# A change to a kernel

A Trainium2 kernel in raw Bass. Each change is traced through the code before it is run; then its result is given, and at the end why.

## The inputs

From the reference program:

~~~python
kernel_name = 'mk_seq_preln_d4_jaxref_r8_f404c4'
~~~

The reference program's inputs, by name, type and shape:

~~~text
L0_attn_x: float32 [8, 512, 128]
L0_attn_Wq: float32 [128, 128]
L0_attn_gq: float32 [128]
L0_attn_bq: float32 [128]
L0_attn_Wk: float32 [128, 128]
L0_attn_gk: float32 [128]
L0_attn_bk: float32 [128]
L0_attn_Wv: float32 [128, 128]
L0_attn_gv: float32 [128]
L0_attn_bv: float32 [128]
L0_attn_Wp: float32 [128, 128]
L0_attn_bp: float32 [128]
L0_ffn_Wm: float32 [128, 128]
L0_ffn_bm: float32 [128]
L0_ffn_expert_emb: float32 [16, 16]
L0_ffn_W1: float32 [16, 16, 64]
L0_ffn_b1: float32 [16, 64]
L0_ffn_W2: float32 [16, 64, 16]
L0_ffn_b2: float32 [16, 16]
L0_ffn_Wo: float32 [128, 128]
L0_ffn_bo: float32 [128]
L1_attn_w_qkv: float32 [384, 128]
L1_attn_w_out: float32 [128, 128]
L1_ffn_index_b: int32 [256]
L1_ffn_index_t: int32 [256]
L1_ffn_sw1: float32 [64, 128]
L1_ffn_sb1: float32 [64]
L1_ffn_sw2: float32 [64, 128]
L1_ffn_sb2: float32 [64]
L1_ffn_sw3: float32 [128, 64]
L1_ffn_sb3: float32 [128]
L1_ffn_s_ln_g: float32 [64]
L1_ffn_s_ln_b: float32 [64]
L1_ffn_sg_w: float32 [1, 128]
L1_ffn_sg_b: float32 [1]
L1_ffn_eg_w: float32 [8, 128]
L1_ffn_eg_b: float32 [8]
L1_ffn_exp_bias: float32 [8]
L1_ffn_ew1: float32 [8, 64, 128]
L1_ffn_eb1: float32 [8, 64]
L1_ffn_ew2: float32 [8, 64, 128]
L1_ffn_eb2: float32 [8, 64]
L1_ffn_ew3: float32 [8, 128, 64]
L1_ffn_eb3: float32 [8, 128]
L1_ffn_sel_ln_g: float32 [64]
L1_ffn_sel_ln_b: float32 [64]
L2_attn_q_w: float32 [16, 64, 128]
L2_attn_q_b: float32 [16, 1, 64]
L2_attn_k_w: float32 [16, 64, 128]
L2_attn_k_b: float32 [16, 1, 64]
L2_attn_v_w: float32 [16, 64, 128]
L2_attn_v_b: float32 [16, 1, 64]
L2_attn_l_w: float32 [128, 1024]
L2_attn_l_b: float32 [1, 128]
L2_ffn_expert_weights: float32 [1024, 2]
L2_ffn_expert_indices: int32 [1024, 2]
L2_ffn_w1_A: float32 [512, 128]
L2_ffn_w1_B: float32 [512, 512]
L2_ffn_w2_A: float32 [512, 512]
L2_ffn_w2_B: float32 [512, 128]
L3_attn_W1: float32 [128, 128]
L3_attn_W2: float32 [128, 128]
L3_attn_bias: float32 [128]
L3_attn_embeddings_table: float32 [21, 128]
L3_ffn_w_gate: float32 [352, 128]
L3_ffn_w_up: float32 [352, 128]
L3_ffn_w_down: float32 [128, 352]
~~~

## The kernel

This version passes the check below. Parts that the changes do not touch are left out, as marked.

~~~python
from contextlib import ExitStack
from itertools import chain
import numpy as np
import concourse.bass as bass
from concourse import mybir
ALU = mybir.AluOpType
ACT = mybir.ActivationFunctionType
F32 = mybir.dt.float32
BF16 = mybir.dt.bfloat16
F16 = mybir.dt.float16
I32 = mybir.dt.int32
AX = mybir.AxisListType.X
NB = 8
EPS = 1e-5
LAST = 8
# ... lines 16 to 72 left out
class Queue:
    def __init__(self, name):
        self.name, self.items, self.marked = name, [], set()
    def __call__(self, fn, *waits):
        self.items.append((_flat(waits), fn(LATER)))
# ... lines 78 to 81 left out
def _flat(x):
    out = []
    for w in x:
# ... lines 85 to 88 left out
        else:
            out.append(w)
    return out
def build(nc, A, out):
    ctx = ExitStack()
    with ctx:
        V, S, G, P, Y = (Queue(n) for n in ("vector", "scalar", "gpsimd", "tensor", "sync"))
# ... lines 96 to 104 left out
        def barrier():
            last = [(q, len(q.items) - 1) for q in (V, S, G, P) if q.items]
            for q in queues:
                q.items.append((list(last), None))
        X = sb("X", [128, 32, 128])
# ... lines 110 to 118 left out
        bank_free = [[] for _ in range(8)]
        turn = [0]
        def bank():
            b = turn[0] % 8
            turn[0] += 1
# ... lines 124 to 135 left out
        a_x = [arrivals(f"a_x{b}") for b in range(NB)]
# ... lines 137 to 145 left out
        for b in range(NB):
            xtok.append(dma(Y, X[:, 4 * b:4 * b + 4, :], xv[:, 4 * b:4 * b + 4, :], a_x[b]))
# ... lines 148 to 158 left out
        rstd, rows, normed, place = {}, {}, {}, {}
        def ln1(b, ready=None):
            i0 = 4 * b
            ts = [V(lambda e: e.bn_stats(st[:, i, :], X[:, i, :]), ready) for i in range(i0, i0 + 4)]
            tm = [V(lambda e: e.bn_aggr(mv[:, i, :], st[:, i, :]), t) for i, t in zip(range(i0, i0 + 4), ts)]
            tv = V(lambda e: e.tensor_scalar(rs[:, i0:i0 + 4], mv[:, i0:i0 + 4, 1], EPS, None, ALU.add), tm)
            rstd[b] = G(lambda e: e.tensor_tensor(rs[:, i0:i0 + 4], rs[:, i0:i0 + 4], C("mhalf")[:, 0:4], ALU.pow), tv, ctok)
# ... lines 166 to 170 left out
        def ln_turn(b, dst=None, evac=None, waits=None, parts=False):
# ... lines 172 to 174 left out
            if parts:
# ... lines 176 to 179 left out
                normed[b] = (rows[b], t2)
# ... lines 181 to 187 left out
            normed[b] = (rows[b], te)
# ... lines 189 to 195 left out
        def ln(b, ready=None):
            ln1(b, ready)
            ln2(b)
            return normed[b]
# ... lines 200 to 202 left out
        def add_rows(b, k, tok, *waits):
            v = X[:, 4 * b:4 * b + 4, :]
            t = V(lambda e: e.tensor_tensor(v, v, ps[:, k, :].rearrange("p (a c) -> p a c", a=4), ALU.add), tok, *waits)
            rel(k, t)
            return t
# ... lines 208 to 219 left out
        skip7 = lambda: plain_bank() if turn[0] % 8 != 7 else (plain_bank(), plain_bank())[1]
        def steps(gen, n):
            for _ in range(n):
                next(gen, None)
        def start_ln(b, ready, waits, parts=False):
            ln1(b, ready)
# ... lines 226 to 230 left out
        class Mixture:
# ... lines 232 to 263 left out
            def batch(self, b, ready=None, waits=None):
                i, tok = b % 2, self.tok
                hT, tp, tr, R = self.hT[i], self.tp[i], self.tr, self.R[i]
                if b < 2:
                    ln1(b, ready)
# ... lines 269 to 275 left out
                tx, te = normed[b]
# ... lines 277 to 347 left out
                if b + 1 < NB and b > 0:
                    ln1(b + 1)
                yield
        def phase0(mix):
            with ExitStack() as c2:
# ... lines 353 to 361 left out
                ln1(0, xtok[0])
                ln2(0)
                ln1(1, xtok[1])
                for b in range(NB):
                    tx, te = normed[b]
                    th = []
                    for w in range(3):
# ... lines 369 to 371 left out
                        th.append(S(lambda e: e.copy(h, ps[:, k, :]), t))
                        rel(k, th[-1])
                    if b + 1 < NB:
                        ln2(b + 1)
                    if b + 2 < NB:
                        ln1(b + 2, xtok[b + 2])
                    for w in range(3):
                        h = H[w][:, 512 * b:512 * b + 512]
                        last_bn.append(V(lambda e: e.bn_stats(bst[:, w, 6 * b:6 * b + 6], h), th[w]))
                    tb.append(bias_rows(b, Wt(0, "bp"), [tx, wtok[0]]))
# ... lines 382 to 395 left out
                for _ in mix.weights():
# ... lines 397 to 429 left out
                def s3(b):
# ... lines 431 to 436 left out
                    evac["x", b] = add_rows(b, k, t, tb[b])
                side = []
                def s4(b):
                    if b == 0:
                        nonlocal_bank[0] = skip7
                        side.append(mix.batch(0, evac["x", 0], normed[0][1]))
                    steps(side[0], 4)
                pipe(NB, [s0, s1, s2, s3, s4])
                for _ in side[0]:
# ... lines 446 to 448 left out
        def phase1(mix):
            load_w(2)
            with ExitStack() as c2:
# ... lines 452 to 493 left out
                def comb(b, hp, half, gs, hh, cs):
# ... lines 495 to 513 left out
                    pend.append((b, hp, half, hh, q, tv))
                pend = []
                def reduce_pending(keep):
                    while len(pend) > keep:
                        b, hp, half, hh, q, tv = pend.pop(0)
# ... lines 519 to 528 left out
                def finish(b):
# ... lines 530 to 533 left out
                    return add_rows(b, 7, ty, tok["bias", b])
                nonlocal_bank[0] = lambda: 7
                NGR = 8 * NB
# ... lines 537 to 542 left out
                for n in range(NGR):
# ... lines 544 to 546 left out
                    for c in range(4):
                        if n + 1 < NGR:
                            b1, hp1, half1 = split(n + 1)
                            made[n + 1].append(mm1(b1, hp1, 4 * half1 + c))
# ... lines 551 to 554 left out
                    if n % 8 == 5:
                        for _ in todo:
# ... lines 557 to 559 left out
                        todo = mix.batch(b + 2) if b + 2 < NB else start_ln(0, done[0], normed[0][1]) if b == NB - 1 else iter(())
                    if half == 1 and n + 3 < NGR:
                        b2, hp2, _ = split(n + 3)
                        gate_load(b2, hp2)
                for _ in todo:
                    pass
                reduce_pending(0)
                finish(NB - 1)
                nonlocal_bank[0] = None
                barrier()
        def layer0():
            with ExitStack() as c2:
                mix = Mixture(c2)
                phase0(mix)
                if LAST > 1:
                    phase1(mix)
        def phase2(rt):
            load_w(3)
            with ExitStack() as c2:
# ... lines 579 to 592 left out
                ln1(1)
                ln_rows(1)
                ln1(2)
                def s0(b):
                    i = b % 2
                    tx, te = normed[b]
# ... lines 599 to 604 left out
                    if b + 1 < NB:
                        ln_turn(b + 1)
                    sides = []
                    for x, d, k, t0, use in ((tk[i], pk[i], kk, tkk, ("kvm", b - 2)), (tq[i], pq[b % 4], kq, t, ("num", b - 4))):
# ... lines 609 to 611 left out
                        sides.append([S(lambda e: e.activation(x[:, :], x[:, :], ACT.Exp, scale=-1.0), ta), tb])
# ... lines 613 to 617 left out
                def feature(b):
                    i = b % 2
                    if b + 2 < NB:
# ... lines 621 to 623 left out
                    if b + 3 < NB:
                        ln1(b + 3)
# ... lines 626 to 667 left out
                def s4(b):
# ... lines 669 to 673 left out
                    tok["x", b] = add_rows(b, k, t)
                def s5(b):
                    ln1(b, tok["x", b])
# ... lines 677 to 682 left out
                for _ in rt.setup():
                    pass
                pipe(NB, [s0, feature, s1, s2, s3, s4, s5, s6, s7])
# ... lines 686 to 688 left out
        class Routing:
# ... lines 690 to 718 left out
            def rows(self, b):
                ln_rows(b, normed[b][1])
                self.bias[b] = bias_rows(b, Wt(3, "sb3"), [rows[b], wtok[3]])
                self.to = []
                for j in range(4):
                    i = 4 * b + j
                    self.to.append(V(lambda e: e.tensor_scalar(self.one[i % 8][:, :], self.idf[:, :], C("tokid")[:, i:i + 1], None, ALU.is_equal),
# ... lines 726 to 735 left out
        class Scaled:
# ... lines 737 to 751 left out
            def scales(self, sq):
# ... lines 753 to 756 left out
                for c, (wn, bn) in enumerate((("qw", "qb"), ("kw", "kb"), ("vw", None))):
# ... lines 758 to 760 left out
                    for _ in range(4):
                        yield
                    ta = []
                    for a in range(2):
                        k = bank()
                        t2 = mm(k, ps[:, k, :], on[:, :], sq[:, 512 * a:512 * a + 512], waits=[t0, self.ton])
                        ta.append(V(lambda e: e.tensor_reduce(nrm[:, c, a:a + 1], ps[:, k, :], AX, ALU.max), t2))
# ... lines 768 to 781 left out
                    tn.append(V(lambda e: e.tensor_scalar(nb[:, c:c + 1], src, 2.0, 2.0 ** -80, ALU.mult, ALU.max), ta))
# ... lines 783 to 794 left out
                for c, bn in enumerate(("qb", "kb")):
                    self.tw.append(V(lambda e: e.tensor_scalar(qkb[:, c, :], w(bn), nb[:, c:c + 1], None, ALU.mult), tnb, wtok[4]))
# ... lines 797 to 805 left out
                self.tw.append(V(lambda e: e.tensor_copy(src[5][1], sq[:, 0:512]), t))
                yield
        def phase3(rt, pre):
            load_w(4)
            with ExitStack() as c2:
# ... lines 811 to 824 left out
                def src(n):
                    return (xm, 0, 2, rt.txm) if n == 0 else (xT, 512 * (n - 1), 4, normed[n - 1][1])
# ... lines 827 to 869 left out
                def s3(n):
# ... lines 871 to 876 left out
                    if n:
                        tok["x", n - 1] = add_rows(n - 1, k, t, rt.bias[n - 1])
# ... lines 879 to 886 left out
                def back(b):
# ... lines 888 to 893 left out
                    tok["x2", b] = add_rows(b, k, t, tok["x", b])
# ... lines 895 to 908 left out
                def experts():
                    th = []
                    for m in range(2):
# ... lines 912 to 919 left out
                        th.append(t2)
# ... lines 921 to 984 left out
                def difference():
# ... lines 986 to 992 left out
                    for m in range(2):
# ... lines 994 to 998 left out
                        tz.append(t2)
                        yield
                    td = []
                    for m in range(2):
# ... lines 1003 to 1008 left out
                        td.append(V(lambda e: e.tensor_scalar(dif[m][:, :], dif[m][:, :], rt.mult[:, m:m + 1], None, ALU.mult), t2, rt.tmul))
# ... lines 1010 to 1018 left out
                for n in range(NB + 4):
                    for k, s in ((2, scaled), (1, gated), (1, s1), (3, s3), (2, s2), (0, s0)):
                        if 0 <= n - k <= NB:
# ... lines 1022 to 1029 left out
                    if n == 3:
                        for _ in chain(ch, ex):
                            pass
                    while n >= 5 and done < min(NB, n - 3) and ("x", done) in tok:
                        for _ in df:
# ... lines 1035 to 1039 left out
                        if done + 1 < NB:
                            places(done + 1)
                    steps(nl, 1)
                while done < NB:
# ... lines 1044 to 1046 left out
                    if done + 1 < NB:
                        places(done + 1)
                for _ in chain(nx, nl):
                    pass
                barrier()
        def phase4(low, pre):
            with ExitStack() as c2:
# ... lines 1054 to 1076 left out
                NHP = NB * 8
                PARTS = ((0, 0), (1, 0), (0, 1))
                def vproj(b, j):
                    k = bank2()
                    for c in range(2):
                        for o, (p, q) in enumerate(PARTS):
                            t = P(lambda e: e.matmul(ps[:, k + c, :], halves(b)[p][:, 128 * j:128 * j + 128],
                                                     part("vw", q, slice(512 * c, 512 * c + 512)), start=(o == 0), stop=(o == 2)),
                                  bank_free[k], bank_free[k + 1], normed[b][1], tw)
# ... lines 1086 to 1091 left out
                def qk(n):
# ... lines 1093 to 1095 left out
                    for c, wn in ((0, "kw"), (1, "qw")):
                        for o, (p, q) in enumerate(PARTS):
                            t = P(lambda e: e.matmul(ps[:, k + c, :], part(wn, q, slice(128 * hp, 128 * hp + 128)), halves(b)[p],
                                                     start=(o == 0), stop=(o == 2)), bank_free[k], bank_free[k + 1], normed[b][1], tw)
                    tok["qk", n] = t
                    t2 = []
                    for c in range(2):
                        bias = qkb[:, 1 - c, hp:hp + 1]
                        t1 = S(lambda e: e.activation(T[x][:, 2 * c, :], ps[:, k + c, :], ACT.Identity, bias=bias), t, tok.get(("kq", n - 2)))
                        t2.append(V(lambda e: e.scalar_tensor_tensor(T[x][:, 2 * c + 1, :], ps[:, k + c, :], bias, T[x][:, 2 * c, :],
# ... lines 1106 to 1117 left out
                def score(n, hh, c):
# ... lines 1119 to 1130 left out
                    for a in range(2):
# ... lines 1132 to 1135 left out
                        tok.setdefault(("E", u), []).append(t2)
# ... lines 1137 to 1159 left out
                def project(n):
# ... lines 1161 to 1165 left out
                    if hp == 7:
                        add_rows(b, KY, t, tok["bias", b])
                def prepare(b, step):
                    if step == 0:
                        ln1(b)
# ... lines 1171 to 1183 left out
                def first_rows():
                    ln1(ORDER[0])
                    yield
                    ln_rows(ORDER[0], normed[0][1], 0)
                    yield
                ahead = None
                for n in range(NHP + 2):
# ... lines 1191 to 1206 left out
                    if 0 <= n - 2:
                        project(n - 2)
                    if n + 2 < NHP:
                        if b + 1 < NB and hp < 6:
                            prepare(b + 1, hp)
                            if hp == 5:
                                prepare(b + 1, 6)
                        if n == 8:
                            load_w(5)
                            ahead = chain(low.scales(xn[:, 4:12, :].rearrange("p a c -> p (a c)"), pre), *(start_ln(i, None, None) for i in (0, 1)), low.gates(), first_rows())
                        if b >= NB // 2:
                            steps(ahead, 1)
                    if now:
                        values(n, 1)
                    if n + 2 < NHP:
                        qk(n + 2)
                    if n + 3 == NHP:
                        load_w(6, tok["qk", NHP - 1])
                for _ in ahead:
                    pass
                nonlocal_bank[0] = None
                barrier()
        MAGIC = 1.5 * 2.0 ** 22
        KS = [128, 128, 96]
        gT7 = sb("gT7", [128, 2, 352])
        dT = sb("dT", [128, 3, 128])
        tok7 = {}
        def quant(x, mag, am, ready=None, free=None, back=V):
            rows, n = x.shape
            nblk = n // 16
            v = x.rearrange("p (a c) -> p a c", c=16)
            sc, iv = am[0:rows, 0, 0:nblk], am[0:rows, 1, 0:nblk]
            mag = mag[0:rows, 0:n]
            bc = lambda a: a.unsqueeze(2).to_broadcast([rows, nblk, 16])
            t = V(lambda e: e.tensor_reduce(sc, v, AX, ALU.max, apply_absolute_value=True), ready, free)
            yield
            t = V(lambda e: e.tensor_scalar(sc, sc, 1.0 / 6.0, 1e-12, ALU.mult, ALU.max), t)
            yield
            t = V(lambda e: e.tensor_scalar(iv, sc, 1.0 + 2.0 ** -22, None, ALU.mult), t)
            yield
            t = V(lambda e: e.reciprocal(iv, iv), t)
            yield
            t = V(lambda e: e.tensor_tensor(v, v, bc(iv), ALU.mult), t)
            yield
            t1 = V(lambda e: e.tensor_scalar(mag.bitcast(I32), x.bitcast(I32), 0x7F800000, None, ALU.bitwise_and), t, free)
            yield
            t1 = V(lambda e: e.tensor_scalar(mag, mag, 1.0, MAGIC, ALU.max, ALU.mult), t1)
            yield
            t = V(lambda e: e.tensor_tensor(x, x, mag, ALU.add), t1)
            yield
            t = back(lambda e: e.tensor_tensor(x, x, mag, ALU.subtract), t)
            yield
            t = back(lambda e: e.tensor_tensor(v, v, bc(sc), ALU.mult), t)
            yield t
        def together(chains):
            last = [None] * len(chains)
            left = set(range(len(chains)))
            while left:
                for i in sorted(left):
                    try:
                        last[i] = next(chains[i]) or last[i]
                    except StopIteration:
                        left.discard(i)
            return last
        def quant_weights(mag, am):
            w = lambda n: Wt(6, n)
            names = ("wg", "wu", "wd")
            chains = [quant(w(n), mag[i], am[i], wtok[6]) for i, n in enumerate(names)]
            for _ in range(9):
                for c in chains:
# ... lines 1277 to 1282 stand in the diff
                for r in range(3):
                    t = P(lambda e: e.transpose(ps[:, k, 128 * r:128 * r + KS[r]], w(names[c])[0:KS[r], 128 * r:128 * r + 128],
                                                ident[0:KS[r], 0:KS[r]]), ts[c], bank_free[k], ctok)
                t = S(lambda e: e.copy(gT7[:, c, :], ps[:, k, 0:352]), t)
                rel(k, t)
                tg.append(t)
            k = bank()
            for r in range(3):
                t = P(lambda e: e.transpose(ps[0:KS[r], k, 128 * r:128 * r + 128], w("wd")[:, 128 * r:128 * r + KS[r]], ident),
                      ts[2], bank_free[k])
            td = S(lambda e: e.copy(dT[:, 0:2, :], ps[:, k, 0:256].rearrange("p (a c) -> p a c", a=2)), t)
            td2 = S(lambda e: e.copy(dT[0:96, 2, :], ps[0:96, k, 256:384]), t)
            rel(k, td, td2)
            tok7["w"] = [tg, td, td2]
            yield
        ORDER = [2, 3, 4, 5, 6, 7, 0, 1]
        class LowRank:
            def __init__(self, ctx2):
                def loc(name, shape, dt=F32):
                    return ctx2.enter_context(nc.sbuf_tensor("p5" + name, shape, dt))
                self.up = loc("up", [128, 2, 4, 2, 512], F16)
                self.nb = loc("nb", [128, 2])
                self.sc = loc("sc", [128, 2])
                self.a_up = arrivals("p5up")
                self.nrm = loc("nrm", [128, 8])
                self.ef = loc("ef", [128, 8, 2])
                self.g = loc("g", [128, 8, 8])
                self.g2 = loc("g2", [128, 8, 8])
            def gates(self):
                ef, g, g2 = self.ef, self.g, self.g2
                t = V(lambda e: e.tensor_copy(ef[:, :, :], ei[:, :, :]), tei)
                yield
                io = C("iota8").unsqueeze(1).to_broadcast([128, 8, 8])
                for j, d in enumerate((g, g2)):
                    t1 = V(lambda e: e.tensor_tensor(d[:, :, :], ef[:, :, j:j + 1].to_broadcast([128, 8, 8]), io, ALU.is_equal), t)
                    t1 = V(lambda e: e.tensor_tensor(d[:, :, :], d[:, :, :], eg[:, :, j:j + 1].to_broadcast([128, 8, 8]), ALU.mult), t1)
                    if j == 0:
                        t0 = t1
                    yield
                self.tg = V(lambda e: e.tensor_tensor(g[:, :, :], g[:, :, :], g2[:, :, :], ALU.add), t1, t0)
                yield
            def scales(self, sq, pre):
                w = lambda n: Wt(5, n)
                ton = pre.ton
                tm, ta = [], None
                for c in range(5):
                    s = w("w1a") if c == 4 else w("w1b")[:, 512 * c:512 * c + 512]
                    o = sq[:, 512 * (c % 2):512 * (c % 2) + 512]
                    t = G(lambda e: e.tensor_tensor(o, s, s, ALU.mult), wtok[5], tm[c - 2] if c > 1 else None)
                    yield
                    k = bank()
                    t = mm(k, ps[:, k, :], pre.on[:, :], o, waits=[t, ton])
                    t = V(lambda e: e.tensor_reduce(self.nrm[:, c:c + 1], ps[:, k, :], AX, ALU.max), t)
                    rel(k, t)
                    tm.append(t)
                    yield
                t = V(lambda e: e.tensor_reduce(self.nb[:, 1:2], self.nrm[:, 0:4], AX, ALU.max), tm)
                t1 = V(lambda e: e.tensor_scalar(self.nb[:, 0:1], self.nrm[:, 4:5], 128.0, None, ALU.mult), tm)
                t = V(lambda e: e.tensor_scalar(self.nb[:, :], self.nb[:, :], 2.0 ** -80, None, ALU.max), t, t1)
                t = G(lambda e: e.tensor_tensor(self.nb[:, :], self.nb[:, :], C("mhalf")[:, 0:2], ALU.pow), t)
                yield
                t = V(lambda e: e.tensor_scalar(self.nb.bitcast(I32)[:, :], self.nb.bitcast(I32)[:, :], 0x7F800000, None, ALU.bitwise_and), t)
                tn = V(lambda e: e.tensor_scalar(self.nb[:, :], self.nb[:, :], 2.0 ** 13, None, ALU.mult), t)
                t = V(lambda e: e.reciprocal(self.sc[:, :], self.nb[:, :]), tn)
                self.tsc = V(lambda e: e.tensor_tensor(self.sc[:, 0:1], self.sc[:, 0:1], self.sc[:, 1:2], ALU.mult), t)
                self.tw = V(lambda e: e.tensor_scalar(w("w1a"), w("w1a"), self.nb[:, 0:1], None, ALU.mult), tn, tm[4])
                yield
                wb = w("w1b").rearrange("p (c n) -> p c n", c=4)
                halves = (slice(0, 64), slice(64, 128))
                for hh, r in enumerate(halves):
                    d1, d2 = self.up[r, 0, :, hh, :], self.up[r, 1, :, hh, :]
# ... lines 1354 to 1356 left out
                    self.tup = dma(Y, self.up[halves[1 - hh], :, :, hh, :], self.up[r, :, :, hh, :], self.a_up, t1, t2)
                    yield
        def phase567(low, xq):
            with ExitStack() as c2:
                def loc(name, shape, dt=F32):
                    return c2.enter_context(nc.sbuf_tensor("p5" + name, shape, dt))
                w, w6 = lambda n: Wt(5, n), lambda n: Wt(6, n)
                gT = loc("gT", [8, 2, 512])
                gbc = [loc(f"gbc{i}", [128, 512]) for i in range(3)]
                aT = [loc(f"aT{i}", [128, 2, 512], F16) for i in range(4)]
                hb = [loc(f"h{i}", [128, 4, 512]) for i in range(4)]
                zg = loc("zg", [128, 4, 512])
                tok = {}
                halves = (slice(0, 64), slice(64, 128))
                ring = [0]
                def evacuated():
                    ring[0] += 1
                    return (0, 1, 4)[ring[0] % 3]
                nonlocal_bank[0] = evacuated
                def gates(b):
                    k = bank()
                    for j in range(4):
                        t = P(lambda e: e.transpose(ps[0:8, k, 128 * j:128 * j + 128], low.g[:, 4 * b + j, :], ident), low.tg, bank_free[k])
                    tok["gT", b] = S(lambda e: e.copy(gT[:, b, :], ps[0:8, k, :]), t)
                    rel(k, tok["gT", b])
                def inner(n):
                    b, c = divmod(n, 4)
                    k = 3
                    t = mm(k, ps[:, k, :], w("w1a")[:, 128 * c:128 * c + 128], xT[:, 512 * b:512 * b + 512], waits=[normed[b][1], low.tw])
                    ts = []
                    for hh, r in enumerate(halves):
                        o = aT[n % 4]
                        t1 = S(lambda e: e.copy(o[r, hh, :], ps[r, k, :]), t, tok.get(("up", n - 4)))
                        ts.append(V(lambda e: e.tensor_tensor(o[halves[1 - hh], hh, :], ps[r, k, :], o[r, hh, :], ALU.subtract), t1,
                                    tok.get(("up", n - 4))))
                    rel(k, *ts)
                    tok["a", n] = ts
                    k = bank()
                    t = mm(k, ps[:, k, :], w6("sel8")[:, 128 * c:128 * c + 128], gT[:, b, :], waits=[tok["gT", b], wtok[6]])
                    t = S(lambda e: e.copy(gbc[n % 3][:, :], ps[:, k, :]), t, tok.get(("zg", n - 3)))
                    rel(k, t)
                    tok["g", n] = t
                def up(n, heads):
                    b, c = divmod(n, 4)
                    for hh in heads:
                        x = (2 * c + hh) % 4
                        for f in range(4):
                            k = bank()
                            for part in range(2):
                                t = mm(k, ps[:, k, :], low.up[:, part, c, hh, 128 * f:128 * f + 128], aT[n % 4][:, hh, :], part == 0, part == 1,
                                       waits=[tok["a", n], low.tup])
                            tok["up", n] = t
                            t = S(lambda e: e.activation(hb[x][:, f, :], ps[:, k, :], ACT.Gelu, scale=low.sc[:, 0:1]), t, tok.get(("hb", x)), low.tsc)
                            rel(k, t)
                        tok["h", n, hh] = t
                def down(n):
                    b, c = divmod(n, 4)
                    k = 2
                    for f in range(4):
                        for hh in range(2):
                            x = (2 * c + hh) % 4
                            ex = 2 * c + hh
                            t = mm(k, ps[64 * hh:64 * hh + 64, k, :], w("w2a")[:, 512 * f + 64 * ex:512 * f + 64 * ex + 64], hb[x][:, f, :],
                                   f == 0, f == 3, waits=[tok["h", n, hh]])
                            tok["hb", x] = t
                    tok["down", n] = k, t
                def down_out(n):
                    b, c = divmod(n, 4)
                    k, t = tok["down", n]
                    t = V(lambda e: e.tensor_tensor(zg[:, c, :], ps[:, k, :], gbc[n % 3][:, :], ALU.mult), t, tok["g", n], tok.get(("out", 0)))
# ... lines 1427 to 1440 stand in the diff
                ac = [loc(f"ac{i}", [128, 512]) for i in range(2)]
                ag = [loc(f"ag{i}", [128, 512]) for i in range(2)]
                at = [loc(f"at{n}", [128, 512]) for n in range(GT - 1)]
                W2m = loc("W2m", [128, PMAX, 128])
                tz = [V(lambda e: e.memset(xp[i][:, 0:20], 0.0)) for i in range(3)]
                tm = [S(lambda e: e.activation(W2m[:, n, :], w6("W2"), ACT.Copy, scale=w6("et")[:, n + 1:n + 2]), wtok[6])
                      for n in range(PMAX)]
                def turn(q):
                    ln_turn(ORDER[q], xp[q % 3][:, 20:532], None, [t for t in (tok.get(("pe", q - 3)), tok.get(("ac", q - 3)), tok.get(("ag", q - 3)))])
                def taps(q):
                    b, i, x = ORDER[q], q % 2, xp[q % 3]
                    tx, te = normed[b]
                    tok["bias", q] = bias_rows(b, w6("bias"), [tx, wtok[6]])
                    made = []
                    for n, m in enumerate(taps_g):
                        o = at[n - 1] if n else ag[i]
                        made.append(S(lambda e: e.activation(o[:, :], x[:, 20 - m:532 - m], ACT.Copy, scale=w6("et")[:, m:m + 1]),
                                      te, tz, wtok[6], tok.get(("ag", q - 1)) if n else tok.get(("y", q - 2))))
                    t = made[0]
                    for n in range(1, GT):
                        t = G(lambda e: e.tensor_tensor(ag[i][:, :], ag[i][:, :], at[n - 1][:, :], ALU.add), t, made[n])
                    tok["ag", q] = t
                def tap_products(q, pt, js):
                    x, te, k = xp[q % 3], normed[ORDER[q]][1], 6 + q % 2
                    for j in js:
                        o = ps[:, k, 128 * j:128 * j + 128]
                        mm(k, o, x[:, 20 + 128 * j:148 + 128 * j], w6("W1"), j == 0, False, waits=[te, wtok[6]], skip=True)
                        for m in range(1, pt + 1):
                            tp = mm(k, o, x[:, 20 - m + 128 * j:148 - m + 128 * j], W2m[:, m - 1, :], False, False, waits=[te, tm, tz], skip=True)
                    tok["pe", q] = tp
                def tap_sum(q, pt):
                    b, i, x = ORDER[q], q % 2, xp[q % 3]
                    t = normed[b][1]
                    for n, m in enumerate(range(pt + 1, M - GT)):
                        s = x[:, 20 - m:532 - m]
                        if n == 0:
                            t = V(lambda e: e.tensor_scalar(ac[i][:, :], s, w6("et")[:, m:m + 1], None, ALU.mult), t, tz, tok.get(("y", q - 2)), wtok[6])
                        else:
                            t = V(lambda e: e.scalar_tensor_tensor(ac[i][:, :], s, w6("et")[:, m:m + 1], ac[i][:, :], ALU.mult, ALU.add), t)
                        yield
                    tok["ac", q] = t
                def mix_taps(q):
                    i, k = q % 2, 6 + q % 2
                    for j in range(4):
                        o = ps[:, k, 128 * j:128 * j + 128]
                        mm(k, o, ag[i][:, 128 * j:128 * j + 128], w6("W2"), False, False, waits=[tok["ag", q]], skip=True)
                        t = mm(k, o, ac[i][:, 128 * j:128 * j + 128], w6("W2"), False, True, waits=[tok["ac", q]], skip=True)
                    tok["y", q] = t
                def add_taps(q):
                    tok["x6", q] = add_rows(ORDER[q], 6 + q % 2, tok["y", q], tok["bias", q])
                xnt = xn[:, 16:32, :].rearrange("p a c -> p (a c)")
                xTt = xT[:, 2048:4096]
                w0t = W[0][:, 2048:4864]
                assert LAY["w6"][1] <= 2048
                NH, NG = 4, NB * 2
                hq = [w0t[:, 704 * i:704 * i + 704] for i in range(NH)]
                hT = [xTt[:, 768 * i:768 * i + 768].rearrange("p (a b c) -> p a b c", a=2, b=3) for i in range(2)]
                hmag = [xnt[:, 0:704], loc("hmag", [128, 704])[:, :]]
                sg = [xnt[:, 704 + 352 * i:1056 + 352 * i] for i in range(3)] + [xTt[:, 1536:1888]]
                wmg = [xnt[:, 384 * i:384 * i + 384] for i in range(3)]
                ham = [loc(f"ham{i}", [128, 2, 44]) for i in range(2)]
                wam = [loc(f"wam{i}", [128, 2, 24]) for i in range(3)]
                tk7 = xq.tok
                def gate_up(g, j):
                    c0 = 1024 + 512 * (g // 2 % 2) + 256 * (g % 2) + 128 * j
                    ks = bank(), bank()
                    for c, k in enumerate(ks):
                        t = mm(k, ps[:, k, 0:352], xT[:, c0:c0 + 128], gT7[:, c, :], waits=[tk7["xT", g // 2], tok7["w"]])
                    tk7["gu", g] = t
                    n = 2 * g + j
                    o = hq[g % NH][:, 352 * j:352 * j + 352]
                    t1 = S(lambda e: e.activation(sg[n % 4], ps[:, ks[0], 0:352], ACT.Silu), t, tk7.get(("h", g - 2)))
                    t2 = S(lambda e: e.copy(o, ps[:, ks[1], 0:352]), t, tk7.get(("ht", g - NH)))
                    rel(ks[0], t1)
                    rel(ks[1], t2)
                    tk7["sg", g, j] = [t1, t2]
                def product(g):
                    ts = []
                    for j in range(2):
                        o = hq[g % NH][:, 352 * j:352 * j + 352]
                        ts.append(V(lambda e: e.tensor_tensor(o, o, sg[(2 * g + j) % 4], ALU.mult), tk7["sg", g, j]))
                    tk7["h", g] = ts
                def hidden(g):
                    for last in quant(hq[g % NH], hmag[g % 2], ham[g % 2], tk7["h", g], tk7.get(("q", g - 2)), G):
                        yield
                    tk7["q", g] = last
                def turn_h(g, j):
                    x = hq[g % NH]
                    k = bank()
                    for r in range(3):
                        t = P(lambda e: e.transpose(ps[0:KS[r], k, 128 * r:128 * r + 128], x[:, 352 * j + 128 * r:352 * j + 128 * r + KS[r]], ident),
                              tk7["q", g], bank_free[k])
                    tk7["ht", g] = t
                    free = tk7.get(("y", g - 2))
                    ta = S(lambda e: e.copy(hT[g % 2][:, j, 0:2, :], ps[:, k, 0:256].rearrange("p (b c) -> p b c", b=2)), t, free)
                    tb = S(lambda e: e.copy(hT[g % 2][0:96, j, 2, :], ps[0:96, k, 256:384]), t, free)
                    rel(k, ta, tb)
                    tk7["hT", g, j] = [ta, tb]
                def down7(q):
                    for j in range(4):
                        g = 2 * q + j // 2
                        for r in range(3):
                            t = mm(5, ps[:, 5, 128 * j:128 * j + 128], hT[g % 2][0:KS[r], j % 2, r, :], dT[0:KS[r], r, :], r == 0, r == 2,
                                   waits=[tk7["hT", g, j % 2], tok7["w"]])
                        tk7["y", g] = t
                def finish(q):
# ... lines 1547 to 1565 stand in the diff
                    if 0 <= q - 1 < NB:
                        chains += [hidden(2 * q - 2), hidden(2 * q - 1)]
                    ahead = NB - 1 if q + 2 == NB - 1 else q + 3
                    if ahead < NB and ahead != NB - 1 or q + 2 == NB - 1:
                        ln1(ORDER[ahead], tok["x6", ahead])
# ... lines 1571 to 1576 stand in the diff
                        product(2 * q)
                        product(2 * q + 1)
                PT = [4, 4, 4, 4, 4, 4, 7, 8]
                AT = {1: 0, 2: 1, 3: 2, 4: 3, 5: 4, 6: 5, 7: 6, 9: 7}
                P7 = 6
                last_step = P7 + NB + 3 if LAST > 7 else 12
                gates(0)
                inner(0)
                gates(1)
                inner(1)
                turn(0)
                ln1(ORDER[1])
                qw = quant_weights(wmg, wam)
                for s in range(last_step):
                    q = AT.get(s)
                    nxt = AT.get(s + 1)
# ... lines 1593 to 1598 stand in the diff
                    if q is not None:
                        taps(q)
                        chains.append(tap_sum(q, PT[q]))
                    fill = []
                    if before is not None:
# ... lines 1604 to 1615 stand in the diff
                        together(chains)
                    if before is not None:
# ... lines 1618 to 1636 stand in the diff
                        steps(qw, 3)
                nonlocal_bank[0] = None
        class Quantised:
            def __init__(self, ctx2):
                def loc(name, shape, dt=F32):
                    return ctx2.enter_context(nc.sbuf_tensor("p7" + name, shape, dt))
                self.mag = [loc(f"xmg{i}", [128, 512]) for i in range(2)]
                self.am = [loc(f"xam{i}", [128, 2, 32]) for i in range(2)]
                self.tok = {}
            def quant(self, q):
                at = 4 + 4 * (q % 3)
                ln_rows(ORDER[q], self.tok.get(("xT", q - 3)), at)
                yield
                for last in quant(xn[:, at:at + 4, :].rearrange("p a c -> p (a c)"), self.mag[q % 2], self.am[q % 2], rows[ORDER[q]],
                                  self.tok.get(("xq", q - 2)), G):
                    yield
                self.tok["xq", q] = last
            def turn(self, q):
                at, c = 4 + 4 * (q % 3), 1024 + 512 * (q % 2)
                k = bank()
                for j in range(4):
                    t = P(lambda e: e.transpose(ps[:, k, 128 * j:128 * j + 128], xn[:, at + j, :], ident), self.tok["xq", q], bank_free[k])
                t = S(lambda e: e.copy(xT[:, c:c + 512], ps[:, k, :]), t, self.tok.get(("gu", 2 * q - 3)))
                rel(k, t)
                self.tok["xT", q] = t
        layer0()
        with ExitStack() as c1:
            pre = Scaled(c1)
            with ExitStack() as c2:
                if LAST > 2:
                    rt = Routing(c2)
                    phase2(rt)
                if LAST > 3:
                    phase3(rt, pre)
            low = LowRank(c1)
            if LAST > 4:
                phase4(low, pre)
            if LAST > 5:
                phase567(low, Quantised(c1))
        if LAST < 8:
            for b in range(NB):
                dma(Y, ov[:, 4 * b:4 * b + 4, :], X[:, 4 * b:4 * b + 4, :], a_o)
        Y.items.append(([(a_o, a_o.n)], None))
        for q in queues:
            for waits, _ in q.items:
                for src, n in waits:
                    if isinstance(src, Queue):
                        src.marked.add(n)
        rank, sems = {}, {}
        for q in queues:
            sems[q] = ctx.enter_context(nc.semaphore("s_" + q.name))
            rank[q] = {n: r + 1 for r, n in enumerate(sorted(q.marked))}
        def run(q):
            def body(eng):
                seen = {}
                for n, (waits, fn) in enumerate(q.items):
                    need = {}
                    for src, at in waits:
                        sem, v = (src.sem, at) if isinstance(src, Arrivals) else (sems[src], rank[src][at])
                        if seen.get(sem.name, 0) < v and need.get(sem.name, (None, 0))[1] < v:
                            need[sem.name] = (sem, v)
                    for name, (sem, v) in need.items():
                        eng.wait_ge(sem, v)
                        seen[name] = v
                    if fn is None:
                        continue
                    if isinstance(fn, tuple):
                        fn[0](eng).then_inc(fn[1].sem, 16)
                        continue
                    ins = fn(eng)
# ... lines 1707 to 1796 left out
~~~

## The check

Each version is built for the chip and then run in the instruction-level simulator with its race detector on. The run must end, and the outputs must be finite and agree with the reference within bounds. A version can fail by a data race, a semaphore race, a deadlock, NaN or inf, wrong values, a read of memory that it has not written, or a refusal by the build. The simulator fills memory that was never written with NaN and refuses most reads of bytes that still belong to an earlier tile.

## Change 1, to the kernel above

~~~diff
--- before.py
+++ after.py
@@ -1277,6 +1277,8 @@
                     next(c)
                 yield
             ts = together(chains)
+            for _ in range(3):
+                yield
             tg = []
             for c in range(2):
                 k = bank()
@@ -1427,14 +1429,14 @@
                     rel(k, t)
                     tok["zg", n] = t
                 def out_rows(b):
-                    k = 3
+                    k = 5
                     for j in range(4):
                         for c in range(4):
                             t = mm(k, ps[:, k, 128 * j:128 * j + 128], zg[:, c, 128 * j:128 * j + 128], w("w2b")[:, 128 * c:128 * c + 128],
                                    c == 0, c == 3, waits=[tok["zg", 4 * b + c]])
                     tok["out", b] = t
                 def out_add(b):
-                    tok["x", b] = add_rows(b, 3, tok["out", b], normed[b][0])
+                    tok["x", b] = add_rows(b, 5, tok["out", b], normed[b][0])
                 M, PMAX, GT = 21, 8, 5
                 taps_g = list(range(M - GT, M))
                 xp = [loc(f"xp{i}", [128, 20 + 512]) for i in range(3)]
@@ -1547,19 +1549,17 @@
                     i = 4 * ORDER[q]
                     t = add_rows(ORDER[q], 5, tk7["y", 2 * q + 1], rows[ORDER[q]])
                     dma(Y, ov[:, i:i + 4, :], X[:, i:i + 4, :], a_o, t)
-                def product_step(q, others, fill):
+                def product_step(q, others, fill, then):
                     if 0 <= q - 3 < NB:
                         down7(q - 3)
-                    if 0 <= q < NB:
-                        xq.turn(q)
                     for g in range(2):
                         for j in range(2):
+                            if fill:
+                                fill.pop(0)()
                             if 0 <= q - 2 < NB:
                                 turn_h(2 * (q - 2) + g, j)
                             if 0 <= q < NB:
                                 gate_up(2 * q + g, j)
-                            if fill:
-                                fill.pop(0)()
                     for f in fill:
                         f()
                     chains = list(others)
@@ -1571,6 +1571,8 @@
                     if 0 <= q + 2 < NB:
                         chains.append(xq.quant(q + 2))
                     together(chains)
+                    for f in then:
+                        f()
                     if 0 <= q - 3 < NB:
                         finish(q - 3)
                     if 0 <= q < NB:
@@ -1593,6 +1595,8 @@
                     before = AT.get(s - 1)
                     if nxt and nxt < 7:
                         ln_rows(ORDER[nxt], normed[ORDER[nxt - 1]][1], 0)
+                    if LAST > 7 and 0 <= s - P7 < NB:
+                        xq.turn(s - P7)
                     if s < 8:
                         up(s, (0, 1))
                     chains = []
@@ -1604,12 +1608,14 @@
                         fill.append(lambda: mix_taps(before))
                     if q is not None:
                         fill += [lambda: tap_products(q, PT[q], (0, 1)), lambda: tap_products(q, PT[q], (2, 3))]
+                    if s == 8:
+                        fill = [lambda: down(7)] + fill + [lambda: (down_out(7), out_rows(1))]
+                    elif 0 <= s - 1 < 8:
+                        fill.append(lambda: down(s - 1))
                     if s == 5:
                         fill.append(lambda: out_rows(0))
-                    if 0 <= s - 1 < 8:
-                        fill.append(lambda: down(s - 1))
                     if LAST > 7 and s >= P7 - 3:
-                        product_step(s - P7, chains, fill)
+                        product_step(s - P7, chains, fill, [lambda: out_add(1), lambda: ln1(ORDER[7], tok["x", 1])] if s == 8 else [])
                     else:
                         for f in fill:
                             f()
@@ -1618,19 +1624,15 @@
                         add_taps(before)
                     if s == 5:
                         out_add(0)
-                    if 0 <= s - 1 < 8:
+                    if 0 <= s - 1 < 7:
                         down_out(s - 1)
                     if nxt and nxt < 7:
                         turn(nxt)
-                    if s == 8:
-                        out_rows(1)
-                        out_add(1)
                     if s + 2 < 8:
                         inner(s + 2)
                     if s and AT.get(s + 2, 8) < 7:
-                        ln1(ORDER[AT[s + 2]])
+                        ln1(ORDER[AT[s + 2]], tok.get(("x", ORDER[AT[s + 2]])))
                     if s == 8:
-                        ln1(ORDER[7], tok["x", 1])
                         ln_rows(ORDER[7], normed[ORDER[6]][1], 0)
                         turn(7)
                     if LAST > 7 and 1 <= s:
~~~

### Trace

1. The hunks, in order.
- H1, `quant_weights`: three more `yield`s between `together(chains)` and the transposes that fill `gT7`, `dT` and set `tok7["w"]`.
- H2, `out_rows`/`out_add`: PSUM bank 3 becomes bank 5, the bank of `down7` and `finish`.
- H3, `product_step`: new argument `then`, run before `finish(q - 3)`; `xq.turn(q)` leaves; `fill` items run ahead of `turn_h`/`gate_up`.
- H4: `xq.turn(s - P7)` moves ahead of `up(s, ...)`; it touches a ring bank (0, 1, 4), `xn`, `xT[:, 1024:2048]`.
- H5: at s = 8 `down(7)` moves to the front of `fill`, which gains `(down_out(7), out_rows(1))` last; at s = 5 `down(4)` precedes `out_rows(0)`; `out_add(1)` and `ln1(ORDER[7])` go into `then`.
- H6: the later `down_out` stops at s - 1 = 6; `ln1(ORDER[...])` gains a wait on `tok.get(("x", ...))`.

2. H1, counting `next(qw)`. `steps(qw, 3)` runs at the end of s = 1, 2, and so on. Calls 1 to 9 (s = 1..3) are the nine chain steps. Before, call 10 (s = 4) ran `together` and the transposes. Now calls 10, 11, 12 (s = 4) stop on the three new yields, and call 13 (end of s = 5) issues the transposes and sets `tok7["w"]`. Is the key read too early? The first reader is `gate_up(0, 0)` at q = 0, s = 6, so it exists. `wmg` aliases `xnt[:, 0:1152]`, shared with `hmag[0]` and `sg`; its last use lies inside `together`, still at s = 4. `mix_taps` reads `w6("W2")`, another name than `wg`, `wu`, `wd`. Nothing is open here.

3. H4. `turn(q)` needs `tok["xq", q]`, made in `product_step(q - 2)`, at s = q + 4, two trips earlier. It writes `xT[:, c:c+512]`, c = 1024 or 1536, after `("gu", 2q - 3)`, set at s - 2. Between the old and the new place stand only `up`, `taps` and `down7`. `inner` reads `xT[:, 0:1024]` only. `hT` and `sg[3]` lie at column 2048 and above. The ring bank is guarded by `bank_free[k]`. The move is harmless.

4. H3, fill before `turn_h`/`gate_up`. Four slots exist. s = 6: `mix_taps(4)`, two `tap_products(5)`, `down(5)`: four items, each one slot earlier on TensorE. They use banks 6, 7 and 2, none from the ring. s = 8: q = `AT.get(8)` is None, before = `AT[7]` = 6, so `fill` is `down(7)`, `mix_taps(6)`, `(down_out(7), out_rows(1))`. `down(7)` needs `("h", 7, hh)` from `up(7)` at s = 7, and bank 2 was released by `down_out(6)` at the end of s = 7. The lambda `down(s - 1)` is called within the same trip. All tokens exist.

5. `down_out(7)` and `zg`. It waits on `tok["down", 7]`, `tok["g", 7]` (from `inner(7)` at s = 5) and `("out", 0)` (s = 5). `out_rows(1)` reads `("zg", 4..7)`: `down_out(4)` at s = 5, 5 at s = 6, 6 at s = 7, 7 just before. At s = 5 `out_rows(0)` still precedes `down_out(4)` in build order, so `tok.get(("out", 0))` is set when `zg[:, 0, :]` is overwritten. On TensorE `out_rows(1)` waits for VectorE's `down_out(7)`, whose own waits point to earlier items; no cycle forms.

6. Bank 5, users by trip. `down7(q - 3)` first runs at q = 3, s = 9; `finish(0)` also at s = 9. `out_rows(0)`/`out_add(0)` run at s = 5, `out_rows(1)`/`out_add(1)` at s = 8. The sequence on bank 5 is: write s5, read s5, write s8, read s8, write s9 (`down7(0)`), read s9 (`finish(0)`), up to `finish(7)` at s = 16 (`last_step` = 17). Each write is built after the previous `add_rows`, which calls `rel(k, t)`. The body of `mm` is left out. Its call sites in `inner` (fixed k = 3), `down` (k = 2) and `down7` pass no `bank_free`, while direct `P(...transpose)` calls do, and `mm` takes k as its first argument; the printed lines point to `mm` applying `bank_free[k]`. With that, `down7(0)` follows `out_add(1)` and `out_rows(1)` follows `out_add(0)`. The ring yields only 0, 1, 4, and phase4 ends on `barrier()`, so no other writer reaches bank 5.

7. Accumulation flags on bank 5. For each j the four matmuls c = 0..3 run with start at c = 0. The Trainium skill, "PSUM — Partial Sum Buffer", states that a first matmul clears the written-bits of the bank, not the data. Group j is complete before group j + 1 starts, so the finished columns keep their sums. Bank 3 is left to `inner` alone, each use released by `rel(k, *ts)`.

8. Writers of `X` rows for b = 0 and 1. `out_add(1)` adds into `X[:, 4:8]` after `normed[1][0]`; `normed[1]` is replaced only by `turn(7)` later in s = 8, so the token is the old one, as needed. `ln1(ORDER[7], tok["x", 1])`, ORDER[7] = 1, follows `out_add(1)` in the `then` list, so the key is set. Does `add_taps(before)` at s = 8 touch those rows? before = 6, ORDER[6] = 0, rows 0:4, disjoint. `finish(q - 3)` with q = 2 is skipped. `ln_rows(ORDER[7], ...)` and `turn(7)` still come after `ln1(1)`.

9. `st`, `mv`, `rs` for b = 1 written earlier in s = 8. `ln1(1)` now precedes `product(4)`, `product(5)` and `add_taps(6)`, none of which reads them. Inside `product_step(2)`: ahead = 5, `ln1(ORDER[5] = 7, tok["x6", 5])` uses indices 28:32 and `xq.quant(4)` uses ORDER[4] = 6. Their previous readers for b = 1 belong to `start_ln(1)` in phase4, behind the barrier. No overlap appears.

10. H6, the new wait. `ln1(ORDER[AT[s + 2]])` runs for s = 1..5 with AT = 2..6, blocks 4, 5, 6, 7, 0. `tok` is this phase's own dict, so `("x", 4..7)` give None, the default of `ready`. At s = 5 `("x", 0)` is the token of `out_add(0)`, built a few lines above on VectorE. The change adds a wait of `bn_stats` on that add. In the old order `down_out(4)` stood between them on VectorE, and it still does. A wait on an earlier item of the same queue can be met.

11. VectorE neighbours. `out_add(1)` follows the last chain step; `ln1(1)` waits on it by semaphore, which the Trainium skill, "VectorE: DVE Perf Modes", requires for a same-engine read after write. `down_out(7)` now precedes the chains of s = 8. Can a later TensorE item it blocks be needed earlier? `out_rows(1)` sits before `turn_h(1, 0)` and `gate_up(5, 0)`; every wait in this builder names an item built earlier, so the graph has no cycle.

12. Legality and space. No tensor is added, no operand changes engine; `add_rows` reads one PSUM input. PSUM collisions: VectorE reads bank 5 only after `tok["out", b]` in `out_add` and after `tk7["y", 2 * q + 1]` in `finish`, each the last matmul, and matmuls complete in program order per the Trainium skill, "TensorE: Matmul & The Clock Gate".

13. Weighing. No missing key, cycle or wrong value turned up. The riskiest new access is `down7(0)` writing bank 5 at s = 9 directly after `out_add(1)` reads it at s = 8; it is closed by `rel(k, t)` in `add_rows`, given that `mm` waits on `bank_free[5]`, a line left out. A data race there is the remaining possibility. The version should pass.

Verdict before the run: it passes the check (chance of passing: 82 in 100).

### Result

The version passed the check.

## Why change 1 passed

A near version failed with a data race:

~~~text
RaceCondition: Single-core race (core 0)
READ(X) without proper synchronization with prior op WRITE(X) which is DVE instruction #2483, but this READ is only synchronized with DVE instructions through #2480.
Prior Instruction I-5584 : DVE TensorTensor wait:S[s_tensor]>=1593 out=[dt.float32@X_set:[[4096, 128], [1, 512]]] in=[dt.float32@X_set:[[4096, 128], [1, 512]], dt.float32@ps_set+2560:[[4096, 128], [1, 512]]] op=AluOpType.add  update:S[s_vector]++1
Current Instruction I-5591 : DVE BNStats out=[dt.float32@st_set:[[192, 128], [1, 6]]] in=[dt.float32@X_set:[[4096, 128], [1, 128]]]  update:S[s_vector]++1
~~~

From that version to this one (the hunks that bear on the fault; 5 others are left out):

~~~diff
--- before.py
+++ after.py
@@ -1619,17 +1625,13 @@
                     if s == 5:
                         out_add(0)
-                    if 0 <= s - 1 < 8:
+                    if 0 <= s - 1 < 7:
                         down_out(s - 1)
                     if nxt and nxt < 7:
                         turn(nxt)
-                    if s == 8:
-                        out_rows(1)
-                        out_add(1)
                     if s + 2 < 8:
                         inner(s + 2)
                     if s and AT.get(s + 2, 8) < 7:
-                        ln1(ORDER[AT[s + 2]])
+                        ln1(ORDER[AT[s + 2]], tok.get(("x", ORDER[AT[s + 2]])))
                     if s == 8:
-                        ln1(ORDER[7], tok["x", 1])
                         ln_rows(ORDER[7], normed[ORDER[6]][1], 0)
                         turn(7)
~~~

The weak place is the end of trip s = 5: `out_add(0)` adds into `X[:, 0:4, :]`, then `ln1(ORDER[6])`, block 0, reads those rows with `bn_stats`, both on VectorE. The rule comes from the message: the read must be synchronized with the write, by a wait or an explicit drain between them, and queue order does not count.

The near version has only the move to bank 5. Its prior instruction I-5584 writes `X_set` at offset 0 from `ps_set+2560` (5 × 512, bank 5), which matches `out_add(0)`. I-5591 is a `BNStats` at `X_set` offset 0 with no wait, which matches `ln1(ORDER[AT[s + 2]])`.

That bare call also stands in the passing kernel. There `add_rows` released bank 3, and `inner(7)` reused it: likely its matmul waited on that release (`mm` is left out), ScalarE's copy waited on the matmul, and VectorE's subtract waited on the copy ahead of `ln1(0)`. Bank 5 cuts that chain. This version passes `tok.get(("x", ORDER[AT[s + 2]]))`, the token of `out_add(0)`, as `ready`, which restores the order directly.

The page cited in step 11 states that a same-engine read after write needs a semaphore, but also that one intervening VectorE op removed the stale read in its measurements. `down_out(4)` intervenes and the message still reports a race, so the two differ. On the chip: not run.

The trace in hindsight. The trace named the wrong main risk: step 13 chose `down7(0)` after `out_add(1)`, while the line that carries the pass is the new wait in `ln1`. Step 10 found that wait and its token, `("x", 0)` at s = 5, but tested only whether it can be met. Step 7 noted "Bank 3 is left to `inner` alone" without asking which order went with the shared bank. Step 2 is false in one point: the last use of `wmg` is the subtract of `mag`, the ninth chain step, built at s = 3; `together` runs only the final multiply by `sc`, which does not touch `wmg`. The step's conclusion stands. Steps 6 and 13 rested on the left-out `mm`; steps 8 and 9 on the left-out parts of `ln_turn` and `start_ln`. The result settles, for the simulator, the open doubt of step 13: no race on bank 5.

To carry over. When an accumulation moves to another PSUM bank in a hand-synchronised kernel, list the later accesses that were ordered only through the old bank's release and reuse, and check that each is still ordered after the earlier access, by a wait on its token or through another chain of waits or a barrier, same-engine accesses included.
